# A change to a kernel

A Trainium2 kernel in raw Bass. Each change is traced through the code before it is run; then its result is given, and at the end why.

## The inputs

The reference program's inputs, by name, type and shape:

~~~text
L0_attn_x: float32 [8, 512, 128]
L0_attn_ln_gamma: float32 [128]
L0_attn_ln_beta: float32 [128]
L0_attn_w_qkv: float32 [3072, 128]
L0_attn_w_out: float32 [128, 1024]
L0_attn_b_out: float32 [128]
L0_ffn_w_gate: int32 [384, 128]
L0_ffn_w_up: int32 [384, 128]
L0_ffn_w_down: int32 [128, 384]
~~~

## The kernel

This version passes the check below. Parts that the changes do not touch are left out, as marked.

~~~python
import concourse.bass as bass
from concourse import mybir
from contextlib import ExitStack
def macaron_block_kernel(nc, x, ln_gamma, ln_beta, w_qkv, w_out, b_out, w_gate, w_up, w_down, out):
    fp32, fp32r, bf16, i32 = mybir.dt.float32, mybir.dt.float32r, mybir.dt.bfloat16, mybir.dt.int32
    ALU, ACT, AX = mybir.AluOpType, mybir.ActivationFunctionType, mybir.AxisListType
    P = 128
    BATCH, SEQ, D = x.shape
    assert D == P
    QT = SEQ // P
    INNER = w_out.shape[1]
    DH = 64
    HEADS = INNER // DH
    PAIRS = HEADS // 2
    HID = w_gate.shape[0]
    HJ = HID // P
    assert HJ == 3
    SCALE_INT8 = 1.0 / 127.0
    SM_SCALE = DH ** -0.5
    EPS = 1e-5
    MASKED = -3.0e38
    WJ = 3 * HJ
    NPREP = 13
    POFF = [0, P, 3 * P, 6 * P]
    PCOLS = 10 * P
    TOFF = [P, 5 * P, 8 * P, 10 * P]
    TCOLS = 11 * P
    TGROUPS = [(P, [(0, q) for q in range(4)]),
# ... lines 29 to 33 left out
    with ctx:
        def sb(name, shape, dt=fp32):
            return ctx.enter_context(nc.sbuf_tensor(name, shape, dt))
        def sem(name):
            return ctx.enter_context(nc.semaphore(name))
# ... lines 39 to 42 left out
        minus_half = sb("minus_half", [P, QT])
        gamma = sb("gamma", [P, 1])
        beta = sb("beta", [P, 1])
        bout = sb("bout", [P, 1])
# ... lines 47 to 58 left out
        xa_hi = sb("xa_hi", [P, BATCH * SEQ], fp32r)
        xa_lo = sb("xa_lo", [P, BATCH * SEQ], fp32r)
        KINDS = ("ffn", "attn")
        VAR_EPS = {"ffn": (1.0, EPS), "attn": (1.0 + EPS, EPS * EPS)}
# ... lines 63 to 68 left out
        xn = {k: sb(f"xn_{k}", [P, QT, D]) for k in KINDS}
        xT_hi = sb("xT_hi", [P, SEQ], fp32r)
# ... lines 71 to 73 left out
        h_hi = sb("h_hi", [P, HJ, SEQ], fp32r)
        h_lo = sb("h_lo", [P, HJ, SEQ], fp32r)
        yT = sb("yT", [P, SEQ])
        xa_f = sb("xa_f", [P, SEQ])
        m_st = sb("m_st", [P, 2, 2 * P], fp32r)
        xv = sb("xv", [P, 2, SEQ], fp32r)
        xq = [xT_hi, xT_lo]
# ... lines 81 to 90 left out
        pt_hi = [sb(f"pt_hi{h}", [P, TCOLS], fp32r) for h in range(2)]
        pt_lo = [sb(f"pt_lo{h}", [P, TCOLS], fp32r) for h in range(2)]
        bank = [ctx.enter_context(nc.psum_tensor(f"bank{i}", [P, SEQ], fp32)) for i in range(8)]
        b_xT, b_g, b_u, b_d, b_back, b_xa = bank[0], bank[1:3], bank[3:5], bank[5], bank[6], bank[7]
        b_s01, b_s2, b_s3 = bank[0], bank[1], bank[2]
        b_t = [bank[3], bank[4]]
        b_x = [bank[5], bank[6]]
        b_y = bank[7]
        SBANK = {3: (b_s3, lambda h: 0), 2: (b_s2, lambda h: 0), 1: (b_s01, lambda h: 2 * P), 0: (b_s01, lambda h: h * P)}
        S_ORDER = [(0, 3), (0, 2), (0, 0), (1, 3), (1, 2), (1, 1)]
        E_ORDER = [(0, 3), (0, 2), (0, 1), (0, 0), (1, 0), (1, 3), (1, 2), (1, 1)]
        NS, NE = len(S_ORDER), len(E_ORDER)
        def s_count(n, h, q):
            return NS * n + S_ORDER.index((0, 0) if (h, q) in ((0, 1), (1, 0)) else (h, q)) + 1
        def e_count(n, h, q):
            return NE * n + E_ORDER.index((h, q)) + 1
        s_ld_ffn, s_ld_x0, s_ld_x = sem("ld_ffn"), sem("ld_x0"), sem("ld_x")
        s_ld_attn, s_ld_vec = sem("ld_attn"), sem("ld_vectors")
        s_ident, s_mask, s_zero = sem("ident_ready"), sem("mask_ready"), sem("zeros_ready")
        s_wf = sem("ffn_w_scaled")
        s_pp, s_ph, s_pl = sem("prep_product"), sem("prep_hi"), sem("prep_lo")
# ... lines 112 to 115 left out
        s_xn = {k: sem(f"normed_{k}") for k in KINDS}
        s_nmr = {k: sem(f"minus_mean_rstd_{k}") for k in KINDS}
        s_xT, s_xh, s_xl = sem("xT_psum"), sem("xT_hi"), sem("xT_lo")
        s_gate, s_up, s_silu, s_h = sem("gate"), sem("up"), sem("silu"), sem("h")
        s_hh, s_hl, s_hl1 = sem("h_hi"), sem("h_lo_0_2"), sem("h_lo_1")
        s_dn, s_yT = sem("down"), sem("ffn_yT")
        s_bk, s_x1 = sem("ffn_back"), sem("ffn_added")
        s_xaT, s_xaf, s_xah, s_xal = sem("xa_psum"), sem("xa_f"), sem("xa_hi"), sem("xa_lo")
# ... lines 124 to 126 left out
        s_T, s_phi, s_plo, s_pv = sem("probsT"), sem("pt_hi"), sem("pt_lo"), sem("pv")
        s_y, s_yb, s_fin = sem("attn_yT"), sem("attn_back"), sem("attn_added")
# ... lines 129 to 134 left out
        def seq_slice(t, b):
            return t[:, bass.ds(b * SEQ, SEQ)]
        def tiles(b):
            return xres[:, bass.ds(b * QT, QT), :]
        def attention_loop(eng, pair):
            pair(0, 0, 0, tail=False)
            with eng.Fori(0, BATCH - 1) as b:
                with eng.Fori(0, PAIRS // 2 - 1) as j:
                    pair(1, b, b * PAIRS + 2 * j + 1)
                    pair(0, b, b * PAIRS + 2 * j + 2)
                pair(1, b, b * PAIRS + (PAIRS - 1))
                pair(0, b + 1, b * PAIRS + PAIRS, done=b)
            with eng.Fori(0, PAIRS // 2 - 1) as j:
                pair(1, BATCH - 1, 2 * j + (1 + (BATCH - 1) * PAIRS))
                pair(0, BATCH - 1, 2 * j + (2 + (BATCH - 1) * PAIRS))
            pair(1, BATCH - 1, BATCH * PAIRS - 1, nxt=False)
        def ffn_phase(step, eng, m0, tail_steps):
            attn = tail_steps is not None
            last = BATCH - 1
            step(0, m0, prev=False, prev2=False, attn=attn)
            if attn:
# ... lines 156 to 160 left out
            step(last, m0 + last, nxt=False, nxt2=False, prev2=attn, attn=attn)
            step(last + 1, m0 + last + 1, cur=False, nxt=False, nxt2=False, prev2=attn, attn=attn)
            if attn:
                tail_steps[0]()
                step(last + 2, m0 + last + 2, cur=False, nxt=False, nxt2=False, prev=False)
                tail_steps[1]()
        block = ctx.enter_context(nc.Block())
        @block.sync
        def _(sp):
            sp.dma_start(xres[:, 0:QT, :], x_v[:, 0:QT, :]).then_inc(s_ld_x0, 16)
            wi = wffn_i[:, :].rearrange("p (w d) -> p w d", d=P)
            sp.dma_start(wi[:, 0:HJ, :], w_gate.rearrange("(j p) d -> p j d", p=P)).then_inc(s_ld_ffn, 16)
            sp.dma_start(wffn_i[:, 2 * HID:3 * HID], w_down).then_inc(s_ld_ffn, 16)
            sp.dma_start(xres[:, QT:, :], x_v[:, QT:, :]).then_inc(s_ld_x, 16)
            sp.dma_start(wqkv_sb[:, :, :], w_qkv.rearrange("(r p) d -> p r d", p=P)).then_inc(s_ld_attn, 16)
            sp.dma_start(wo_sb[:, :], w_out).then_inc(s_ld_attn, 16)
            sp.wait_ge(s_pl, NPREP - 2)
            sp.wait_ge(s_xal, BATCH)
            def stage_m(j, n):
                if not isinstance(n, int):
                    sp.wait_ge(s_t, 2 * n)
                sp.dma_start(m_st[:, 0, :].bitcast(fp32), m_hi[:, bass.ds(j * 2 * P, 2 * P)].bitcast(fp32)).then_inc(s_mst, 16)
                sp.dma_start(m_st[:, 1, :].bitcast(fp32), m_lo[:, bass.ds(j * 2 * P, 2 * P)].bitcast(fp32)).then_inc(s_mst, 16)
            def stage_x(b):
                if not isinstance(b, int):
                    sp.wait_ge(s_u, 2 * PAIRS * b)
                sp.dma_start(xv[:, 0, :].bitcast(fp32), seq_slice(xa_hi, b).bitcast(fp32)).then_inc(s_xv, 16)
                sp.dma_start(xv[:, 1, :].bitcast(fp32), seq_slice(xa_lo, b).bitcast(fp32)).then_inc(s_xv, 16)
                if not isinstance(b, int):
                    sp.wait_ge(s_s, NS * PAIRS * b)
                sp.dma_start(xq[0][:, :].bitcast(fp32), seq_slice(xa_hi, b).bitcast(fp32)).then_inc(s_xq, 16)
                sp.dma_start(xq[1][:, :].bitcast(fp32), seq_slice(xa_lo, b).bitcast(fp32)).then_inc(s_xq, 16)
            stage_m(0, 0)
            stage_x(0)
            with sp.Fori(1, PAIRS) as j:
                stage_m(j, j)
            with sp.Fori(1, BATCH) as b:
                stage_m(0, b * PAIRS)
                stage_x(b)
                with sp.Fori(1, PAIRS) as j:
# ... lines 201 to 206 left out
        def _(pool):
# ... lines 208 to 224 left out
            def factors(k, i):
                pool.wait_ge(s_ve[k], i + 1)
                pool.tensor_tensor(rstd[k][:, :], vareps[k][:, :], minus_half[:, :], ALU.pow).then_inc(s_rs[k], 1)
                pool.wait_ge(s_rs[k], i + 1)
                pool.tensor_tensor(nmr[k][:, :], negmean[k][:, :], rstd[k][:, :], ALU.mult).then_inc(s_nmr[k], 1)
            def ffn_step(c, m, cur=True, nxt=True, nxt2=True, prev=True, prev2=True, attn=True):
                if nxt2:
                    pool.wait_ge(s_xn["ffn"], m + 2)
                    factors("ffn", m + 2)
                if cur:
                    pool.wait_ge(s_hh, HJ * m + 2)
                    pool.tensor_tensor(h_lo[:, 1, :], h_f[:, 1, :], h_hi[:, 1, :].bitcast(fp32),
                                       ALU.subtract).then_inc(s_hl1, 1)
                if prev and attn:
                    if prev2:
                        pool.wait_ge(s_xn["attn"], c - 1)
                    factors("attn", c - 1)
                if prev2:
                    pool.wait_ge(s_xah, c - 1)
                    pool.tensor_tensor(seq_slice(xa_lo, c - 2), xa_f[:, :], seq_slice(xa_hi, c - 2).bitcast(fp32),
                                       ALU.subtract).then_inc(s_xal, 1)
            def nothing():
                pass
            factors("ffn", 0)
            pool.wait_ge(s_xn["ffn"], 1)
            factors("ffn", 1)
            ffn_phase(ffn_step, pool, 0, (nothing, nothing))
            def normalise(n, h, q):
                cols = prob[h][:, POFF[q]:POFF[q] + P * (q + 1)]
                pool.wait_ge(s_rc, e_count(n, h, q))
                pool.sem_inc(s_held, 1)
                pool.tensor_scalar(cols, cols, rrec[:, h, q:q + 1], 1.0, ALU.mult, ALU.mult).then_inc(s_nrm, 1)
            with pool.Fori(0, BATCH * PAIRS) as n:
                for h, q in E_ORDER:
                    normalise(n, h, q)
            factors("ffn", BATCH)
            pool.wait_ge(s_xn["ffn"], BATCH + 1)
            factors("ffn", BATCH + 1)
            ffn_phase(ffn_step, pool, BATCH, None)
        @block.scalar
        def _(act):
# ... lines 266 to 274 left out
            def tile_of(chunk):
                return lambda t: xres[:, bass.ds(chunk * QT + t, 1), :].rearrange("p a d -> p (a d)")
            def norm(k, i, src):
                act.wait_ge(s_nmr[k], i + 1)
                for t in range(QT):
                    last = act.activation(xn[k][:, t, :], src(t), ACT.Identity, bias=nmr[k][:, t:t + 1],
                                          scale=rstd[k][:, t:t + 1])
                last.then_inc(s_xn[k], 1)
            def ffn_step(c, m, cur=True, nxt=True, nxt2=True, prev=True, prev2=True, attn=True):
                def hidden(j):
                    act.wait_ge(s_gate, HJ * m + (j + 1))
                    act.activation(silu_g[:, j % 2, :], b_g[j % 2][:, :], ACT.Silu).then_inc(s_silu, 1)
                def hidden_hi(j):
                    act.wait_ge(s_h, HJ * m + (j + 1))
                    act.activation(h_hi[:, j, :], h_f[:, j % 2, :], ACT.Copy).then_inc(s_hh, 1)
                if cur:
                    hidden(0)
                if prev:
                    act.wait_ge(s_dn, m)
                    act.activation(yT[:, :], b_d[:, :], ACT.Copy).then_inc(s_yT, 1)
                if cur:
                    hidden_hi(0)
                    hidden(1)
                if prev2:
                    if not isinstance(c, int) or c > 2:
                        act.wait_ge(s_xaT, c - 2)
                    norm("attn", c - 2, tile_of(c - 2))
                if cur:
                    hidden_hi(1)
                    hidden(2)
                if nxt:
                    act.wait_ge(s_xT, m + 2)
                    act.activation(xT_hi[:, :], b_xT[:, :], ACT.Copy).then_inc(s_xh, 1)
                if cur:
                    hidden_hi(2)
                if nxt2:
                    norm("ffn", m + 2, tile_of(c + 2))
                if prev2:
                    act.wait_ge(s_xaf, c - 1)
                    act.activation(seq_slice(xa_hi, c - 2), xa_f[:, :], ACT.Copy).then_inc(s_xah, 1)
            def prepare_m_wo():
                for i in range(4):
                    act.wait_ge(s_pp, i + 4)
                    act.activation(four_heads(m_hi, i), four(bank[i + 3]), ACT.Copy, scale=SM_SCALE).then_inc(s_ph, 1)
                for i in range(2):
                    act.wait_ge(s_pp, i + 8)
                    act.activation(woT[:, i * SEQ:(i + 1) * SEQ], bank[i][:, :], ACT.Copy).then_inc(s_ph, 1)
            def prepare_n():
                for i in range(4):
                    act.wait_ge(s_pp, i + 10)
                    act.activation(four_heads(n_hi, i), four(bank[i + 3]), ACT.Copy).then_inc(s_ph, 1)
            def first_input(m):
                norm("ffn", m, tile_of(0))
                act.wait_ge(s_xT, m + 1)
                act.activation(xT_hi[:, :], b_xT[:, :], ACT.Copy).then_inc(s_xh, 1)
                norm("ffn", m + 1, tile_of(1))
            first_input(0)
            ffn_phase(ffn_step, act, 0, (prepare_m_wo, prepare_n))
            def pt_split(h, k, groups):
                if groups[0] == 0 and (not isinstance(k, int) or k > 1):
                    act.wait_ge(s_pv, k - 1)
                for g in groups:
                    off, w = TGROUPS[g][0], P * len(TGROUPS[g][1])
                    act.wait_ge(s_T, 3 * k + (g + 1))
                    act.activation(pt_hi[h][:, off:off + w], b_t[g % 2][:, 0:w], ACT.Copy).then_inc(s_phi, 1)
            def softmax(h, n):
                for eh, q in (E_ORDER[0:5] if h == 0 else E_ORDER[5:8]):
                    if not isinstance(n, int) or n > 0:
                        if q == 3:
                            act.wait_ge(s_T, 6 * n - 3 + 3 * h)
                        if (eh, q) == (1, 0):
                            act.wait_ge(s_T, 6 * n - 2)
                    sbank, off = SBANK[q]
                    act.wait_ge(s_max, s_count(n, eh, q))
                    act.activation(prob[eh][:, POFF[q]:POFF[q] + P * (q + 1)],
                                   sbank[:, off(eh):off(eh) + P * (q + 1)],
                                   ACT.Exp, bias=negm[:, eh, q:q + 1], scale=1.0,
                                   accum_out=rsum[:, eh, q:q + 1]).then_inc(s_exp, 1)
            def attn_y(b):
                act.wait_ge(s_pv, HEADS * (b + 1))
                act.activation(yT[:, :], b_y[:, :], ACT.Identity, bias=bout[:, :], scale=1.0).then_inc(s_y, 1)
            def scores_side(m):
                for h in range(2):
                    act.wait_ge(s_t, 2 * m + (h + 1))
                    if not isinstance(m, int) or m > 0:
                        act.wait_ge(s_s, NS * m - (3 if h == 0 else 0))
                    act.activation(t_hi[:, :, h, :], four(b_x[h]), ACT.Copy).then_inc(s_xhi, 1)
            def values_hi(buf, n, i):
# ... lines 363 to 365 left out
            def pair(i, b, n, tail=True, done=None, nxt=True):
                if tail:
                    pt_split(1, 2 * n - 1, (2,))
                softmax(0, n)
                values_hi(i, n, 0)
                values_hi(i, n, 1)
                if done is not None:
                    attn_y(done)
                pt_split(0, 2 * n, (0, 1, 2))
                softmax(1, n)
                if nxt:
                    scores_side(n + 1)
                pt_split(1, 2 * n + 1, (0, 1))
            scores_side(0)
            attention_loop(act, pair)
            pt_split(1, BATCH * HEADS - 1, (2,))
            attn_y(BATCH - 1)
            first_input(BATCH)
            ffn_phase(ffn_step, act, BATCH, None)
        @block.vector
        def _(dve):
            def stats(k, i, src):
                dve.sem_inc(s_held, 1)
                for t in range(QT):
                    last = dve.bn_stats(bnst[k][:, t, :], src(t))
                last.then_inc(s_st[k], 1)
                dve.wait_ge(s_st[k], i + 1)
                dve.sem_inc(s_held, 1)
                for t in range(QT):
                    last = dve.bn_aggr(bnmv[k][:, t, :], bnst[k][:, t, :])
                last.then_inc(s_mv[k], 1)
                dve.wait_ge(s_mv[k], i + 1)
                dve.tensor_scalar(negmean[k][:, :], bnmv[k][:, :, 0], -1.0, None, ALU.mult)
                dve.tensor_scalar(vareps[k][:, :], bnmv[k][:, :, 1], *VAR_EPS[k], ALU.mult, ALU.add).then_inc(s_ve[k], 1)
            def tile_of(chunk):
                return lambda t: xres[:, bass.ds(chunk * QT + t, 1), :].rearrange("p a d -> p (a d)")
            def flat(chunk):
                return tiles(chunk).rearrange("p t d -> p (t d)")
            def input_lo(m):
                dve.wait_ge(s_xh, m + 1)
                dve.tensor_tensor(xT_lo[:, :], b_xT[:, :], xT_hi[:, :].bitcast(fp32), ALU.subtract).then_inc(s_xl, 1)
            def hidden(m, j):
                dve.wait_ge(s_silu, HJ * m + (j + 1))
                dve.wait_ge(s_up, HJ * m + (j + 1))
                if j == 0 and (not isinstance(m, int) or m > 0):
                    dve.wait_ge(s_hl, 2 * m)
                if j == 2:
                    dve.wait_ge(s_hl, 2 * m + 1)
                dve.tensor_tensor(h_f[:, j % 2, :], silu_g[:, j % 2, :], b_u[j % 2][:, :], ALU.mult).then_inc(s_h, 1)
            def hidden_lo(m, j):
                dve.wait_ge(s_hh, HJ * m + (j + 1))
                dve.tensor_tensor(h_lo[:, j, :], h_f[:, j % 2, :], h_hi[:, j, :].bitcast(fp32),
                                  ALU.subtract).then_inc(s_hl, 1)
            def ffn_step(c, m, cur=True, nxt=True, nxt2=True, prev=True, prev2=True, attn=True):
                if cur:
                    hidden(m, 0)
                if nxt2:
                    stats("ffn", m + 2, tile_of(c + 2))
                if cur:
                    hidden_lo(m, 0)
                    hidden(m, 1)
                if prev:
                    dve.wait_ge(s_bk, m)
                    dve.scalar_tensor_tensor(flat(c - 1), b_back[:, :], 0.5, flat(c - 1),
                                             ALU.mult, ALU.add).then_inc(s_x1, 1)
                if cur:
                    hidden(m, 2)
                if nxt:
                    input_lo(m + 1)
                if cur:
                    hidden_lo(m, 2)
                if prev2:
                    if not isinstance(c, int) or c > 2:
                        dve.wait_ge(s_xal, c - 2)
                    dve.wait_ge(s_xaT, c - 1)
                    dve.tensor_scalar(xa_f[:, :], b_xa[:, :], gamma[:, :], beta[:, :],
                                      ALU.mult, ALU.add).then_inc(s_xaf, 1)
                if prev and attn:
                    dve.wait_ge(s_x1, c)
                    stats("attn", c - 1, tile_of(c - 1))
            def prepare_m():
                for i in range(4):
                    dve.wait_ge(s_ph, i + 4)
                    dve.scalar_tensor_tensor(four_heads(m_lo, i), four(bank[i + 3]), SM_SCALE,
                                             four_heads(m_hi, i).bitcast(fp32), ALU.mult, ALU.subtract).then_inc(s_pl, 1)
            def prepare_n():
                for i in range(4):
                    dve.wait_ge(s_ph, i + 10)
                    dve.tensor_tensor(four_heads(n_lo, i), four(bank[i + 3]), four_heads(n_hi, i).bitcast(fp32),
                                      ALU.subtract).then_inc(s_pl, 1)
            dve.wait_ge(s_ld_x0, 16)
            stats("ffn", 0, tile_of(0))
            dve.wait_ge(s_ld_ffn, 48)
            dve.tensor_scalar(wffn_f[:, :], wffn_i[:, :], SCALE_INT8, None, ALU.mult).then_inc(s_wf, 1)
            for i in range(3):
                cols = slice(i * SEQ, min((i + 1) * SEQ, WJ * P))
                dve.wait_ge(s_ph, i + 1)
                dve.tensor_tensor(wffn_lo[:, cols], bank[i + 5][:, 0:cols.stop - cols.start],
                                  wffn_hi[:, cols].bitcast(fp32), ALU.subtract).then_inc(s_pl, 1)
            input_lo(0)
            dve.wait_ge(s_ld_x, 16)
            dve.wait_ge(s_ld_vec, 48)
            stats("ffn", 1, tile_of(1))
            ffn_phase(ffn_step, dve, 0, (prepare_m, prepare_n))
            def pt_split(h, k, groups):
                for g in groups:
                    off, w = TGROUPS[g][0], P * len(TGROUPS[g][1])
                    dve.wait_ge(s_phi, 3 * k + (g + 1))
                    dve.tensor_tensor(pt_lo[h][:, off:off + w], b_t[g % 2][:, 0:w],
                                      pt_hi[h][:, off:off + w].bitcast(fp32), ALU.subtract).then_inc(s_plo, 1)
# ... lines 476 to 483 left out
            def recip(n, h, q):
                dve.wait_ge(s_exp, e_count(n, h, q))
                dve.reciprocal(rrec[:, h, q:q + 1], rsum[:, h, q:q + 1]).then_inc(s_rc, 1)
            def values_lo(buf, n, i):
                rows = slice(2 * i, 2 * i + 2)
                dve.wait_ge(s_xhi, 4 * n + (i + 3))
                dve.tensor_tensor(u_lo[buf][:, rows, :, :].rearrange("p k h d -> p (k h d)"), b_x[i][:, :],
                                  u_hi[buf][:, rows, :, :].rearrange("p k h d -> p (k h d)").bitcast(fp32),
                                  ALU.subtract).then_inc(s_xlo, 1)
# ... lines 493 to 503 left out
                if h == 0:
                    recip(n, 0, 0)
                    recip(n, 1, 0)
            def attn_add(b):
                dve.wait_ge(s_yb, b + 1)
                dve.tensor_tensor(tiles(b).rearrange("p t d -> p (t d)"), b_t[1][:, :],
                                  tiles(b).rearrange("p t d -> p (t d)"), ALU.add).then_inc(s_fin, 1)
            def scores_side(m):
                for h in range(2):
                    dve.wait_ge(s_xhi, 4 * m + (h + 1))
                    dve.tensor_tensor(t_lo[:, :, h, :], four(b_x[h]), t_hi[:, :, h, :].bitcast(fp32),
                                      ALU.subtract).then_inc(s_xlo, 1)
            def pair(i, b, n, tail=True, done=None, nxt=True):
                softmax(0, n, tail)
                values_lo(i, n, 0)
                values_lo(i, n, 1)
                pt_split(0, 2 * n, (0, 1))
                softmax(1, n, True)
                if done is not None:
                    attn_add(done)
                if nxt:
                    scores_side(n + 1)
                pt_split(1, 2 * n + 1, (0, 1))
            scores_side(0)
            attention_loop(dve, pair)
            pt_split(1, BATCH * HEADS - 1, (2,))
            dve.wait_ge(s_fin, BATCH - 1)
            stats("ffn", BATCH, tile_of(0))
            attn_add(BATCH - 1)
            dve.wait_ge(s_fin, BATCH)
            input_lo(BATCH)
            stats("ffn", BATCH + 1, tile_of(1))
            ffn_phase(ffn_step, dve, BATCH, None)
        @block.tensor
        def _(pe):
# ... lines 539 to 549 left out
            def transpose4(dst, src):
                for t in range(QT):
                    last = pe.transpose(dst[:, t * P:(t + 1) * P], src(t), ident[:, :])
                return last
            def ffn_input(m):
                pe.wait_ge(s_xn["ffn"], m + 1)
                transpose4(b_xT, lambda t: xn["ffn"][:, t, :]).then_inc(s_xT, 1)
            def ffn_w(part, j):
                cols = slice((part * HJ + j) * P, (part * HJ + j + 1) * P)
                return wffn_hi[:, cols], wffn_lo[:, cols]
            def gate_up(m, j):
                if j == 0 and (not isinstance(m, int) or m > 0):
                    pe.wait_ge(s_h, HJ * m)
                if j == 2:
                    pe.wait_ge(s_h, HJ * m + 1)
                split_product(b_g[j % 2][:, :], ffn_w(0, j), (xT_hi[:, :], xT_lo[:, :])).then_inc(s_gate, 1)
                split_product(b_u[j % 2][:, :], ffn_w(1, j), (xT_hi[:, :], xT_lo[:, :])).then_inc(s_up, 1)
            def down(m, j):
                if j == 1:
                    pe.wait_ge(s_hl1, m + 1)
                else:
                    pe.wait_ge(s_hl, 2 * m + (1 if j == 0 else 2))
                last = split_product(b_d[:, :], ffn_w(2, j), (h_hi[:, j, :], h_lo[:, j, :]),
                                     start=j == 0, stop=j == HJ - 1)
                if j == HJ - 1:
                    last.then_inc(s_dn, 1)
            def ffn_step(c, m, cur=True, nxt=True, nxt2=True, prev=True, prev2=True, attn=True):
                if cur:
                    pe.wait_ge(s_xl, m + 1)
                    gate_up(m, 0)
                if prev:
                    down(m - 1, 2)
                if cur:
                    gate_up(m, 1)
                if prev:
                    pe.wait_ge(s_yT, m)
                    transpose4(b_back, lambda t: yT[:, t * P:(t + 1) * P]).then_inc(s_bk, 1)
                if cur:
                    gate_up(m, 2)
                if nxt:
                    ffn_input(m + 1)
                if cur:
                    down(m, 0)
                if prev2:
                    pe.wait_ge(s_xn["attn"], c - 1)
                    if not isinstance(c, int) or c > 2:
                        pe.wait_ge(s_xaf, c - 2)
                    transpose4(b_xa, lambda t: xn["attn"][:, t, :]).then_inc(s_xaT, 1)
                if cur:
                    down(m, 1)
            def head_rows(part, head):
# ... lines 601 to 603 left out
            def prepare_m_wo():
                pe.wait_ge(s_x1, BATCH)
                pe.wait_ge(s_ld_attn, 32)
                for i in range(4):
                    for k, head in enumerate(heads_of(i)):
                        last = pe.matmul(bank[i + 3][:, k * P:(k + 1) * P], head_rows(1, head), head_rows(0, head),
                                         start=True, stop=True)
                    last.then_inc(s_pp, 1)
                for i in range(2):
                    for k in range(4):
                        last = pe.transpose(bank[i][:, k * P:(k + 1) * P],
                                            wo_sb[:, (4 * i + k) * P:(4 * i + k + 1) * P], ident[:, :])
                    last.then_inc(s_pp, 1)
            def prepare_n():
                pe.wait_ge(s_ph, 9)
                for i in range(4):
                    pe.wait_ge(s_pl, i + 4)
                    for k, head in enumerate(heads_of(i)):
                        half = slice(DH * (head % 2), DH * (head % 2) + DH)
                        last = pe.matmul(bank[i + 3][:, k * P:(k + 1) * P], head_rows(2, head),
                                         woT[half, (head // 2) * P:(head // 2 + 1) * P], start=True, stop=True)
                    last.then_inc(s_pp, 1)
            ffn_input(0)
            pe.wait_ge(s_pl, 3)
            ffn_phase(ffn_step, pe, 0, (prepare_m_wo, prepare_n))
            pe.wait_ge(s_xal, BATCH)
            pe.wait_ge(s_pl, NPREP - 2)
            pe.wait_ge(s_mask, 3)
            pe.wait_ge(s_zero, 6)
            def transpose_probs(h, k, groups, done=None):
                for g in groups:
                    if g == 0:
# ... lines 636 to 696 left out
                        last = split_product(b_x[i][:, (kt % 2) * 2 * P:(kt % 2 + 1) * 2 * P],
                                             (xv[:, 0, rows], xv[:, 1, rows]), (n_hi[:, cols], n_lo[:, cols]))
                    last.then_inc(s_u, 1)
            def attn_back():
                transpose4(b_t[1], lambda t: yT[:, t * P:(t + 1) * P]).then_inc(s_yb, 1)
            def scores_side(b, m):
                pe.wait_ge(s_mst, 32 * (m + 1))
                for h in range(2):
                    if not isinstance(m, int) or m > 0:
                        pe.wait_ge(s_xlo, 4 * m - 1 + h)
                    cols = slice(h * P, (h + 1) * P)
                    split_product(b_x[h][:, :], (m_st[:, 0, cols], m_st[:, 1, cols]),
                                  (seq_slice(xa_hi, b), seq_slice(xa_lo, b))).then_inc(s_t, 1)
            def pair(i, b, n, tail=True, done=None, nxt=True):
# ... lines 711 to 720 left out
                scores(1, b, n, (1,))
                if done is not None:
                    pe.wait_ge(s_plo, 6 * n + 2)
                    pe.wait_ge(s_y, done + 1)
                    attn_back()
                if nxt:
                    scores_side((n + 1) // PAIRS, n + 1)
                probs_values(0, 2 * n, i, n, first=done is not None or not tail, done=done)
                transpose_probs(1, 2 * n + 1, (0, 1), done)
            scores_side(0, 0)
            attention_loop(pe, pair)
            k = BATCH * HEADS - 1
            transpose_probs(1, k, (2,))
            probs_values(1, k, 1, BATCH * PAIRS - 1, last_of_seq=True)
            ffn_input(BATCH)
            pe.wait_ge(s_y, BATCH)
            attn_back()
            ffn_phase(ffn_step, pe, BATCH, None)
_INS = ['L0_attn_x', 'L0_attn_ln_gamma', 'L0_attn_ln_beta', 'L0_attn_w_qkv', 'L0_attn_w_out', 'L0_attn_b_out',
        'L0_ffn_w_gate', 'L0_ffn_w_up', 'L0_ffn_w_down']
def kernel(**inputs):
# ... lines 742 to 747 left out
    for name in _INS:
        a = _np.ascontiguousarray(inputs[name])
        arrays[f"in_{name}_dram"] = a
        args.append(nc.dram_tensor(f"in_{name}_dram", a.shape, _mybir.dt.from_np(a.dtype), kind="ExternalInput").ap())
    shape = arrays["in_L0_attn_x_dram"].shape
    args.append(nc.dram_tensor("out_0_dram", shape, _mybir.dt.float32, kind="ExternalOutput").ap())
# ... lines 754 to 757 left out
~~~

## The check

Each version is built for the chip and then run in the instruction-level simulator with its race detector on. The run must end, and the outputs must be finite and agree with the reference within bounds. A version can fail by a data race, a semaphore race, a deadlock, NaN or inf, wrong values, a read of memory that it has not written, or a refusal by the build. The simulator fills memory that was never written with NaN and refuses most reads of bytes that still belong to an earlier tile. The race detector takes semaphore waits and drains, with what follows from them, as order. Queue order serves between TensorE's matmuls and transposes, except in the row-tile case below; on another engine it does not order a compute instruction's write after an earlier compute instruction's read, whatever the distance. It also counts as data races, when nothing orders them, two engines on one PSUM bank and 32-partition quadrant, reads included; two matmuls from different row tiles of one tiling mode into one bank and quadrant; and two Pool instructions in which different Q7 cores both read or both write the same 16 partitions, the cores being counted from each operand's start partition. A wait on an engine's compute instruction covers its earlier compute instructions. Most reads of SBUF or PSUM bytes last written under another tensor's name are refused, padding included.

## Change 1, to the kernel above

~~~diff
--- before.py
+++ after.py
@@ -74,6 +74,7 @@
         h_hi = sb("h_hi", [P, HJ, SEQ], fp32r)
         h_lo = sb("h_lo", [P, HJ, SEQ], fp32r)
         yT = sb("yT", [P, SEQ])
+        table = sb("table", [P, 1])
         xa_f = sb("xa_f", [P, SEQ])
         m_st = sb("m_st", [P, 2, 2 * P], fp32r)
         xv = sb("xv", [P, 2, SEQ], fp32r)
@@ -91,7 +92,7 @@
         pt_hi = [sb(f"pt_hi{h}", [P, TCOLS], fp32r) for h in range(2)]
         pt_lo = [sb(f"pt_lo{h}", [P, TCOLS], fp32r) for h in range(2)]
         bank = [ctx.enter_context(nc.psum_tensor(f"bank{i}", [P, SEQ], fp32)) for i in range(8)]
-        b_xT, b_g, b_u, b_d, b_back, b_xa = bank[0], bank[1:3], bank[3:5], bank[5], bank[6], bank[7]
+        b_xT, b_g, b_d, b_back, b_u, b_xa = bank[0], bank[1:3], bank[3], bank[4], bank[5:7], bank[7]
         b_s01, b_s2, b_s3 = bank[0], bank[1], bank[2]
         b_t = [bank[3], bank[4]]
         b_x = [bank[5], bank[6]]
@@ -148,8 +149,8 @@
                 pair(1, BATCH - 1, 2 * j + (1 + (BATCH - 1) * PAIRS))
                 pair(0, BATCH - 1, 2 * j + (2 + (BATCH - 1) * PAIRS))
             pair(1, BATCH - 1, BATCH * PAIRS - 1, nxt=False)
-        def ffn_phase(step, eng, m0, tail_steps):
-            attn = tail_steps is not None
+        def ffn_phase(step, eng, m0, prepare):
+            attn = prepare is not None
             last = BATCH - 1
             step(0, m0, prev=False, prev2=False, attn=attn)
             if attn:
@@ -161,9 +162,7 @@
             step(last, m0 + last, nxt=False, nxt2=False, prev2=attn, attn=attn)
             step(last + 1, m0 + last + 1, cur=False, nxt=False, nxt2=False, prev2=attn, attn=attn)
             if attn:
-                tail_steps[0]()
-                step(last + 2, m0 + last + 2, cur=False, nxt=False, nxt2=False, prev=False)
-                tail_steps[1]()
+                prepare()
         block = ctx.enter_context(nc.Block())
         @block.sync
         def _(sp):
@@ -174,26 +173,31 @@
             sp.dma_start(xres[:, QT:, :], x_v[:, QT:, :]).then_inc(s_ld_x, 16)
             sp.dma_start(wqkv_sb[:, :, :], w_qkv.rearrange("(r p) d -> p r d", p=P)).then_inc(s_ld_attn, 16)
             sp.dma_start(wo_sb[:, :], w_out).then_inc(s_ld_attn, 16)
-            sp.wait_ge(s_pl, NPREP - 2)
-            sp.wait_ge(s_xal, BATCH)
             def stage_m(j, n):
                 if not isinstance(n, int):
                     sp.wait_ge(s_t, 2 * n)
+                else:
+                    sp.wait_ge(s_pl, 7)
                 sp.dma_start(m_st[:, 0, :].bitcast(fp32), m_hi[:, bass.ds(j * 2 * P, 2 * P)].bitcast(fp32)).then_inc(s_mst, 16)
                 sp.dma_start(m_st[:, 1, :].bitcast(fp32), m_lo[:, bass.ds(j * 2 * P, 2 * P)].bitcast(fp32)).then_inc(s_mst, 16)
             def stage_x(b):
                 if not isinstance(b, int):
                     sp.wait_ge(s_u, 2 * PAIRS * b)
+                else:
+                    sp.wait_ge(s_xal, 1)
                 sp.dma_start(xv[:, 0, :].bitcast(fp32), seq_slice(xa_hi, b).bitcast(fp32)).then_inc(s_xv, 16)
                 sp.dma_start(xv[:, 1, :].bitcast(fp32), seq_slice(xa_lo, b).bitcast(fp32)).then_inc(s_xv, 16)
                 if not isinstance(b, int):
                     sp.wait_ge(s_s, NS * PAIRS * b)
+                else:
+                    sp.wait_ge(s_up, HJ * BATCH)
                 sp.dma_start(xq[0][:, :].bitcast(fp32), seq_slice(xa_hi, b).bitcast(fp32)).then_inc(s_xq, 16)
                 sp.dma_start(xq[1][:, :].bitcast(fp32), seq_slice(xa_lo, b).bitcast(fp32)).then_inc(s_xq, 16)
             stage_m(0, 0)
             stage_x(0)
             with sp.Fori(1, PAIRS) as j:
                 stage_m(j, j)
+            sp.wait_ge(s_xal, BATCH)
             with sp.Fori(1, BATCH) as b:
                 stage_m(0, b * PAIRS)
                 stage_x(b)
@@ -227,11 +231,15 @@
                 pool.tensor_tensor(rstd[k][:, :], vareps[k][:, :], minus_half[:, :], ALU.pow).then_inc(s_rs[k], 1)
                 pool.wait_ge(s_rs[k], i + 1)
                 pool.tensor_tensor(nmr[k][:, :], negmean[k][:, :], rstd[k][:, :], ALU.mult).then_inc(s_nmr[k], 1)
+            def attn_lo(i):
+                pool.wait_ge(s_xah, i + 1)
+                pool.tensor_tensor(seq_slice(xa_lo, i), xa_f[:, :], seq_slice(xa_hi, i).bitcast(fp32),
+                                   ALU.subtract).then_inc(s_xal, 1)
             def ffn_step(c, m, cur=True, nxt=True, nxt2=True, prev=True, prev2=True, attn=True):
                 if nxt2:
                     pool.wait_ge(s_xn["ffn"], m + 2)
                     factors("ffn", m + 2)
-                if cur:
+                if cur and attn:
                     pool.wait_ge(s_hh, HJ * m + 2)
                     pool.tensor_tensor(h_lo[:, 1, :], h_f[:, 1, :], h_hi[:, 1, :].bitcast(fp32),
                                        ALU.subtract).then_inc(s_hl1, 1)
@@ -240,24 +248,24 @@
                         pool.wait_ge(s_xn["attn"], c - 1)
                     factors("attn", c - 1)
                 if prev2:
-                    pool.wait_ge(s_xah, c - 1)
-                    pool.tensor_tensor(seq_slice(xa_lo, c - 2), xa_f[:, :], seq_slice(xa_hi, c - 2).bitcast(fp32),
-                                       ALU.subtract).then_inc(s_xal, 1)
-            def nothing():
-                pass
+                    attn_lo(c - 2)
             factors("ffn", 0)
             pool.wait_ge(s_xn["ffn"], 1)
             factors("ffn", 1)
-            ffn_phase(ffn_step, pool, 0, (nothing, nothing))
+            ffn_phase(ffn_step, pool, 0, lambda: attn_lo(BATCH - 1))
             def normalise(n, h, q):
                 cols = prob[h][:, POFF[q]:POFF[q] + P * (q + 1)]
                 pool.wait_ge(s_rc, e_count(n, h, q))
                 pool.sem_inc(s_held, 1)
                 pool.tensor_scalar(cols, cols, rrec[:, h, q:q + 1], 1.0, ALU.mult, ALU.mult).then_inc(s_nrm, 1)
-            with pool.Fori(0, BATCH * PAIRS) as n:
+            with pool.Fori(0, BATCH * PAIRS - 1) as n:
                 for h, q in E_ORDER:
                     normalise(n, h, q)
+            for h, q in E_ORDER[0:5]:
+                normalise(BATCH * PAIRS - 1, h, q)
             factors("ffn", BATCH)
+            for h, q in E_ORDER[5:]:
+                normalise(BATCH * PAIRS - 1, h, q)
             pool.wait_ge(s_xn["ffn"], BATCH + 1)
             factors("ffn", BATCH + 1)
             ffn_phase(ffn_step, pool, BATCH, None)
@@ -280,7 +288,23 @@
                     last = act.activation(xn[k][:, t, :], src(t), ACT.Identity, bias=nmr[k][:, t:t + 1],
                                           scale=rstd[k][:, t:t + 1])
                 last.then_inc(s_xn[k], 1)
+            def input_hi(m):
+                act.wait_ge(s_xT, m + 1)
+                act.activation(xT_hi[:, :], b_xT[:, :], ACT.Copy).then_inc(s_xh, 1)
+            def attn_norm(i):
+                if not isinstance(i, int) or i > 0:
+                    act.wait_ge(s_xaT, i)
+                norm("attn", i, tile_of(i))
+            def attn_hi(i):
+                act.wait_ge(s_xaf, i + 1)
+                act.activation(seq_slice(xa_hi, i), xa_f[:, :], ACT.Copy).then_inc(s_xah, 1)
+            def attn_y(b):
+                act.wait_ge(s_pv, HEADS * (b + 1))
+                act.activation(yT[:, :], b_y[:, :], ACT.Identity, bias=bout[:, :], scale=1.0).then_inc(s_y, 1)
+            def load_table(func):
+                act.activation(table[:, :], minus_half[:, 0:1], func)
             def ffn_step(c, m, cur=True, nxt=True, nxt2=True, prev=True, prev2=True, attn=True):
+                last_phase_begins = isinstance(m, int) and m == BATCH and not attn
                 def hidden(j):
                     act.wait_ge(s_gate, HJ * m + (j + 1))
                     act.activation(silu_g[:, j % 2, :], b_g[j % 2][:, :], ACT.Silu).then_inc(s_silu, 1)
@@ -289,29 +313,29 @@
                     act.activation(h_hi[:, j, :], h_f[:, j % 2, :], ACT.Copy).then_inc(s_hh, 1)
                 if cur:
                     hidden(0)
+                if last_phase_begins:
+                    attn_y(BATCH - 1)
                 if prev:
                     act.wait_ge(s_dn, m)
                     act.activation(yT[:, :], b_d[:, :], ACT.Copy).then_inc(s_yT, 1)
                 if cur:
                     hidden_hi(0)
                     hidden(1)
+                if last_phase_begins:
+                    norm("ffn", BATCH + 1, tile_of(1))
                 if prev2:
-                    if not isinstance(c, int) or c > 2:
-                        act.wait_ge(s_xaT, c - 2)
-                    norm("attn", c - 2, tile_of(c - 2))
+                    attn_norm(c - 2)
                 if cur:
                     hidden_hi(1)
                     hidden(2)
                 if nxt:
-                    act.wait_ge(s_xT, m + 2)
-                    act.activation(xT_hi[:, :], b_xT[:, :], ACT.Copy).then_inc(s_xh, 1)
+                    input_hi(m + 1)
                 if cur:
                     hidden_hi(2)
                 if nxt2:
                     norm("ffn", m + 2, tile_of(c + 2))
                 if prev2:
-                    act.wait_ge(s_xaf, c - 1)
-                    act.activation(seq_slice(xa_hi, c - 2), xa_f[:, :], ACT.Copy).then_inc(s_xah, 1)
+                    attn_hi(c - 2)
             def prepare_m_wo():
                 for i in range(4):
                     act.wait_ge(s_pp, i + 4)
@@ -323,13 +347,18 @@
                 for i in range(4):
                     act.wait_ge(s_pp, i + 10)
                     act.activation(four_heads(n_hi, i), four(bank[i + 3]), ACT.Copy).then_inc(s_ph, 1)
-            def first_input(m):
-                norm("ffn", m, tile_of(0))
-                act.wait_ge(s_xT, m + 1)
-                act.activation(xT_hi[:, :], b_xT[:, :], ACT.Copy).then_inc(s_xh, 1)
-                norm("ffn", m + 1, tile_of(1))
-            first_input(0)
-            ffn_phase(ffn_step, act, 0, (prepare_m_wo, prepare_n))
+            def prepare():
+                prepare_m_wo()
+                attn_norm(BATCH - 1)
+                load_table(ACT.Exp)
+                prepare_n()
+                attn_hi(BATCH - 1)
+            norm("ffn", 0, tile_of(0))
+            act.wait_ge(s_zero, 6)
+            load_table(ACT.Silu)
+            input_hi(0)
+            norm("ffn", 1, tile_of(1))
+            ffn_phase(ffn_step, act, 0, prepare)
             def pt_split(h, k, groups):
                 if groups[0] == 0 and (not isinstance(k, int) or k > 1):
                     act.wait_ge(s_pv, k - 1)
@@ -350,9 +379,6 @@
                                    sbank[:, off(eh):off(eh) + P * (q + 1)],
                                    ACT.Exp, bias=negm[:, eh, q:q + 1], scale=1.0,
                                    accum_out=rsum[:, eh, q:q + 1]).then_inc(s_exp, 1)
-            def attn_y(b):
-                act.wait_ge(s_pv, HEADS * (b + 1))
-                act.activation(yT[:, :], b_y[:, :], ACT.Identity, bias=bout[:, :], scale=1.0).then_inc(s_y, 1)
             def scores_side(m):
                 for h in range(2):
                     act.wait_ge(s_t, 2 * m + (h + 1))
@@ -375,28 +401,36 @@
                 softmax(1, n)
                 if nxt:
                     scores_side(n + 1)
+                else:
+                    norm("ffn", BATCH, tile_of(0))
+                    load_table(ACT.Silu)
                 pt_split(1, 2 * n + 1, (0, 1))
             scores_side(0)
             attention_loop(act, pair)
+            input_hi(BATCH)
             pt_split(1, BATCH * HEADS - 1, (2,))
-            attn_y(BATCH - 1)
-            first_input(BATCH)
             ffn_phase(ffn_step, act, BATCH, None)
         @block.vector
         def _(dve):
-            def stats(k, i, src):
+            def stats_tiles(k, src):
                 dve.sem_inc(s_held, 1)
                 for t in range(QT):
                     last = dve.bn_stats(bnst[k][:, t, :], src(t))
                 last.then_inc(s_st[k], 1)
+            def stats_merge(k, i):
                 dve.wait_ge(s_st[k], i + 1)
                 dve.sem_inc(s_held, 1)
                 for t in range(QT):
                     last = dve.bn_aggr(bnmv[k][:, t, :], bnst[k][:, t, :])
                 last.then_inc(s_mv[k], 1)
+            def stats_end(k, i):
                 dve.wait_ge(s_mv[k], i + 1)
                 dve.tensor_scalar(negmean[k][:, :], bnmv[k][:, :, 0], -1.0, None, ALU.mult)
                 dve.tensor_scalar(vareps[k][:, :], bnmv[k][:, :, 1], *VAR_EPS[k], ALU.mult, ALU.add).then_inc(s_ve[k], 1)
+            def stats(k, i, src):
+                stats_tiles(k, src)
+                stats_merge(k, i)
+                stats_end(k, i)
             def tile_of(chunk):
                 return lambda t: xres[:, bass.ds(chunk * QT + t, 1), :].rearrange("p a d -> p (a d)")
             def flat(chunk):
@@ -415,34 +449,53 @@
             def hidden_lo(m, j):
                 dve.wait_ge(s_hh, HJ * m + (j + 1))
                 dve.tensor_tensor(h_lo[:, j, :], h_f[:, j % 2, :], h_hi[:, j, :].bitcast(fp32),
-                                  ALU.subtract).then_inc(s_hl, 1)
+                                  ALU.subtract).then_inc(s_hl1 if j == 1 else s_hl, 1)
+            def attn_add(b):
+                dve.wait_ge(s_yb, b + 1)
+                dve.tensor_tensor(flat(b), b_t[1][:, :], flat(b), ALU.add).then_inc(s_fin, 1)
+            def attn_input(i):
+                if not isinstance(i, int) or i > 0:
+                    dve.wait_ge(s_xal, i)
+                dve.wait_ge(s_xaT, i + 1)
+                dve.tensor_scalar(xa_f[:, :], b_xa[:, :], gamma[:, :], beta[:, :],
+                                  ALU.mult, ALU.add).then_inc(s_xaf, 1)
             def ffn_step(c, m, cur=True, nxt=True, nxt2=True, prev=True, prev2=True, attn=True):
+                last_phase_begins = isinstance(m, int) and m == BATCH and not attn
                 if cur:
                     hidden(m, 0)
                 if nxt2:
-                    stats("ffn", m + 2, tile_of(c + 2))
+                    stats_tiles("ffn", tile_of(c + 2))
                 if cur:
                     hidden_lo(m, 0)
+                if nxt2:
+                    stats_merge("ffn", m + 2)
+                if cur:
                     hidden(m, 1)
+                if nxt2:
+                    stats_end("ffn", m + 2)
+                if last_phase_begins:
+                    attn_add(BATCH - 1)
                 if prev:
                     dve.wait_ge(s_bk, m)
                     dve.scalar_tensor_tensor(flat(c - 1), b_back[:, :], 0.5, flat(c - 1),
                                              ALU.mult, ALU.add).then_inc(s_x1, 1)
+                if prev and attn:
+                    dve.wait_ge(s_x1, c)
+                    stats_tiles("attn", tile_of(c - 1))
+                if cur and not attn:
+                    hidden_lo(m, 1)
                 if cur:
                     hidden(m, 2)
                 if nxt:
                     input_lo(m + 1)
+                if prev and attn:
+                    stats_merge("attn", c - 1)
                 if cur:
                     hidden_lo(m, 2)
+                if prev and attn:
+                    stats_end("attn", c - 1)
                 if prev2:
-                    if not isinstance(c, int) or c > 2:
-                        dve.wait_ge(s_xal, c - 2)
-                    dve.wait_ge(s_xaT, c - 1)
-                    dve.tensor_scalar(xa_f[:, :], b_xa[:, :], gamma[:, :], beta[:, :],
-                                      ALU.mult, ALU.add).then_inc(s_xaf, 1)
-                if prev and attn:
-                    dve.wait_ge(s_x1, c)
-                    stats("attn", c - 1, tile_of(c - 1))
+                    attn_input(c - 2)
             def prepare_m():
                 for i in range(4):
                     dve.wait_ge(s_ph, i + 4)
@@ -466,7 +519,11 @@
             dve.wait_ge(s_ld_x, 16)
             dve.wait_ge(s_ld_vec, 48)
             stats("ffn", 1, tile_of(1))
-            ffn_phase(ffn_step, dve, 0, (prepare_m, prepare_n))
+            def prepare():
+                prepare_m()
+                prepare_n()
+                attn_input(BATCH - 1)
+            ffn_phase(ffn_step, dve, 0, prepare)
             def pt_split(h, k, groups):
                 for g in groups:
                     off, w = TGROUPS[g][0], P * len(TGROUPS[g][1])
@@ -504,10 +561,6 @@
                 if h == 0:
                     recip(n, 0, 0)
                     recip(n, 1, 0)
-            def attn_add(b):
-                dve.wait_ge(s_yb, b + 1)
-                dve.tensor_tensor(tiles(b).rearrange("p t d -> p (t d)"), b_t[1][:, :],
-                                  tiles(b).rearrange("p t d -> p (t d)"), ALU.add).then_inc(s_fin, 1)
             def scores_side(m):
                 for h in range(2):
                     dve.wait_ge(s_xhi, 4 * m + (h + 1))
@@ -515,6 +568,9 @@
                                       ALU.subtract).then_inc(s_xlo, 1)
             def pair(i, b, n, tail=True, done=None, nxt=True):
                 softmax(0, n, tail)
+                if not nxt:
+                    dve.wait_ge(s_fin, BATCH - 1)
+                    stats("ffn", BATCH, tile_of(0))
                 values_lo(i, n, 0)
                 values_lo(i, n, 1)
                 pt_split(0, 2 * n, (0, 1))
@@ -526,12 +582,8 @@
                 pt_split(1, 2 * n + 1, (0, 1))
             scores_side(0)
             attention_loop(dve, pair)
+            input_lo(BATCH)
             pt_split(1, BATCH * HEADS - 1, (2,))
-            dve.wait_ge(s_fin, BATCH - 1)
-            stats("ffn", BATCH, tile_of(0))
-            attn_add(BATCH - 1)
-            dve.wait_ge(s_fin, BATCH)
-            input_lo(BATCH)
             stats("ffn", BATCH + 1, tile_of(1))
             ffn_phase(ffn_step, dve, BATCH, None)
         @block.tensor
@@ -558,6 +610,8 @@
                 cols = slice((part * HJ + j) * P, (part * HJ + j + 1) * P)
                 return wffn_hi[:, cols], wffn_lo[:, cols]
             def gate_up(m, j):
+                if j == 0:
+                    pe.wait_ge(s_xl, m + 1)
                 if j == 0 and (not isinstance(m, int) or m > 0):
                     pe.wait_ge(s_h, HJ * m)
                 if j == 2:
@@ -573,16 +627,28 @@
                                      start=j == 0, stop=j == HJ - 1)
                 if j == HJ - 1:
                     last.then_inc(s_dn, 1)
+            def attn_back(b):
+                pe.wait_ge(s_y, b + 1)
+                transpose4(b_t[1], lambda t: yT[:, t * P:(t + 1) * P]).then_inc(s_yb, 1)
+            def attn_input(i):
+                pe.wait_ge(s_xn["attn"], i + 1)
+                if not isinstance(i, int) or i > 0:
+                    pe.wait_ge(s_xaf, i)
+                transpose4(b_xa, lambda t: xn["attn"][:, t, :]).then_inc(s_xaT, 1)
             def ffn_step(c, m, cur=True, nxt=True, nxt2=True, prev=True, prev2=True, attn=True):
-                if cur:
-                    pe.wait_ge(s_xl, m + 1)
+                last_phase_begins = isinstance(m, int) and m == BATCH and not attn
+                if cur and not last_phase_begins:
                     gate_up(m, 0)
                 if prev:
                     down(m - 1, 2)
                 if cur:
                     gate_up(m, 1)
+                if last_phase_begins:
+                    attn_back(BATCH - 1)
                 if prev:
                     pe.wait_ge(s_yT, m)
+                    if isinstance(m, int) and m == BATCH + 1:
+                        pe.wait_ge(s_fin, BATCH)
                     transpose4(b_back, lambda t: yT[:, t * P:(t + 1) * P]).then_inc(s_bk, 1)
                 if cur:
                     gate_up(m, 2)
@@ -591,10 +657,7 @@
                 if cur:
                     down(m, 0)
                 if prev2:
-                    pe.wait_ge(s_xn["attn"], c - 1)
-                    if not isinstance(c, int) or c > 2:
-                        pe.wait_ge(s_xaf, c - 2)
-                    transpose4(b_xa, lambda t: xn["attn"][:, t, :]).then_inc(s_xaT, 1)
+                    attn_input(c - 2)
                 if cur:
                     down(m, 1)
             def head_rows(part, head):
@@ -625,8 +688,11 @@
                     last.then_inc(s_pp, 1)
             ffn_input(0)
             pe.wait_ge(s_pl, 3)
-            ffn_phase(ffn_step, pe, 0, (prepare_m_wo, prepare_n))
-            pe.wait_ge(s_xal, BATCH)
+            def prepare():
+                prepare_m_wo()
+                prepare_n()
+                attn_input(BATCH - 1)
+            ffn_phase(ffn_step, pe, 0, prepare)
             pe.wait_ge(s_pl, NPREP - 2)
             pe.wait_ge(s_mask, 3)
             pe.wait_ge(s_zero, 6)
@@ -697,9 +763,8 @@
                         last = split_product(b_x[i][:, (kt % 2) * 2 * P:(kt % 2 + 1) * 2 * P],
                                              (xv[:, 0, rows], xv[:, 1, rows]), (n_hi[:, cols], n_lo[:, cols]))
                     last.then_inc(s_u, 1)
-            def attn_back():
-                transpose4(b_t[1], lambda t: yT[:, t * P:(t + 1) * P]).then_inc(s_yb, 1)
             def scores_side(b, m):
+                pe.wait_ge(s_xal, b + 1)
                 pe.wait_ge(s_mst, 32 * (m + 1))
                 for h in range(2):
                     if not isinstance(m, int) or m > 0:
@@ -721,20 +786,18 @@
                 scores(1, b, n, (1,))
                 if done is not None:
                     pe.wait_ge(s_plo, 6 * n + 2)
-                    pe.wait_ge(s_y, done + 1)
-                    attn_back()
+                    attn_back(done)
                 if nxt:
                     scores_side((n + 1) // PAIRS, n + 1)
                 probs_values(0, 2 * n, i, n, first=done is not None or not tail, done=done)
                 transpose_probs(1, 2 * n + 1, (0, 1), done)
             scores_side(0, 0)
             attention_loop(pe, pair)
+            ffn_input(BATCH)
             k = BATCH * HEADS - 1
             transpose_probs(1, k, (2,))
+            gate_up(BATCH, 0)
             probs_values(1, k, 1, BATCH * PAIRS - 1, last_of_seq=True)
-            ffn_input(BATCH)
-            pe.wait_ge(s_y, BATCH)
-            attn_back()
             ffn_phase(ffn_step, pe, BATCH, None)
 _INS = ['L0_attn_x', 'L0_attn_ln_gamma', 'L0_attn_ln_beta', 'L0_attn_w_qkv', 'L0_attn_w_out', 'L0_attn_b_out',
         'L0_ffn_w_gate', 'L0_ffn_w_up', 'L0_ffn_w_down']
~~~

### Trace

1. The diff, in its order.
   - `table` [P,1] is added.
   - Banks are renumbered: `b_d`=3, `b_back`=4, `b_u`=5 and 6. `b_xT`=0, `b_g`=1 and 2, and `b_xa`=7 stay.
   - `ffn_phase` takes one `prepare()`. The extra tail step goes away.
   - SP: the two waits at the top become `s_pl` 7, `s_xal` 1, `s_up` HJ*BATCH, and later `s_xal` BATCH.
   - Pool: `attn_lo` is factored out, the `h_lo` column 1 work runs only in phase one, and the last pair's normalisation is split around `factors("ffn", BATCH)`.
   - ACT: helpers, `load_table`, early `norm` and `input_hi`, and `attn_y` moved into the first step of phase two.
   - DVE: `stats` is cut into `stats_tiles`, `stats_merge` and `stats_end` and spread through the step. `attn_input` moves last. `hidden_lo(m, 1)` runs in phase two. `attn_add(BATCH-1)` moves.
   - PE: `gate_up(BATCH, 0)`, `ffn_input(BATCH)` and `attn_back` move. `scores_side` waits `s_xal` b+1.

2. Left out: part of `ffn_phase`, and parts of `pair`, `softmax`, `scores`, `probs_values` and others. The `ffn_step` bodies of Pool, ACT, DVE and PE are printed whole, and so are the calls for c = last and c = last+1.

3. `table`: does ACT read `minus_half` before it is written? `norm("ffn", 0)` waits for `s_nmr`, raised after Pool has itself used `minus_half` in `pow`. That wait covers Pool's earlier instructions, so the fill of `minus_half` is ordered if Pool makes it. The filling lines are not shown.

4. Banks at `prepare`. PE starts with `pe.wait_ge(s_x1, BATCH)`. The last `s_x1` follows `s_bk`, which follows `s_yT`, so the readers of `b_d` (3) and `b_back` (4) are done. DVE's reads of `b_u` (5, 6) are earlier on the queue that raised `s_x1`. `scores_side(0, 0)` writes banks 5 and 6 after `s_pl` 11 (3+4+4), which follows the reads made in `prepare_n`. The renumbering holds here.

5. SP. `s_pl` 7 is 3 weight splits plus 4 of `prepare_m`, so `m_hi` and `m_lo` are complete. `s_xal` 1 covers slice 0 of `xa_hi` and `xa_lo`. `s_up` HJ*BATCH means every phase-one `gate_up` has finished, so overwriting `xT_hi` and `xT_lo` through `xq` is ordered.

6. Early second phase. `gate_up(BATCH, 0)` writes banks 1 and 5. It waits `s_xl` BATCH+1, raised by `input_lo(BATCH)`, which waits `s_xh` after ACT's last softmax. `values_lo` precedes it on DVE. Both banks' readers are covered. `ffn_input(BATCH)` writes bank 0 after `s_xn["ffn"]` BATCH+1, raised by the norm that follows `softmax(1, n)` on ACT. That is covered too.

7. Phase two `h_f[:, 1, :]`: DVE reads it in `hidden_lo(m, 1)` and overwrites it in `hidden(m+1, 1)`. PE's `down(m, 1)` waits `s_hl1` m+1 before `gate_up(m+1, 1)`, whose `s_up` the writer awaits. Ordered. The removed `s_fin` BATCH wait on DVE is replaced in effect: PE waits `s_hl1` BATCH+1, which comes after `attn_add`, before DVE's next `hidden` can pass.

8. The spread attention statistics. Pool's `factors("attn", i)` reads `vareps["attn"]` and `negmean["attn"]`, single buffers. DVE's `stats_end("attn", i+1)` overwrites both. What orders the write after the reads?
   - Before the change, `stats("attn", c - 1, ...)` stood after `dve.wait_ge(s_xaT, c - 1)`. That count comes from PE after `s_xn["attn"]` c-1, which ACT raises after `s_nmr["attn"]` c-1, which Pool raises at the end of `factors("attn", c-2)`. The wait protected the buffers.
   - Now `stats_end("attn", c - 1)` stands before `attn_input(c - 2)`, which holds that wait.

9. A middle step, cur=True. `hidden_lo(m, 2)` comes before `stats_end` and waits `s_hh` 3m+3. ACT raises that in `hidden_hi(2)`, after `attn_norm(c - 2)` has waited `s_nmr["attn"]` c-1. So the factors of c-2 are done. Middle steps are ordered by this other route. Step c = last has cur=True and is ordered likewise.

10. Step last+1, c = BATCH, cur=False. Take BATCH=4 for the numbers; the argument needs only c = m = BATCH. DVE runs, in order: wait `s_bk` 4, add, wait `s_x1` 4, `stats_tiles`, `stats_merge`, `stats_end("attn", 3)`, and then `attn_input(2)`. No `hidden_lo` exists in this step. The only cross-engine wait before `stats_end` is `s_bk` 4.
    - `s_bk` 4 needs `s_yT` 4. ACT raises that at `if prev:`, before `attn_norm(2)` in the same step. So ACT's wait on `s_nmr["attn"]` 3 comes later and is not covered. ACT's latest covered wait there is `s_nmr["attn"]` 2, from step 3.
    - PE before it: `down(3, 2)` waits `s_hl` 8, and `down(3, 1)` waits `s_hl1` 4. Pool raises `s_hl1` 4 in step 3 before its `factors("attn", 2)`, so that count does not cover the factors. `attn_input(1)` on PE needs `s_xn["attn"]` 2, hence only `factors("attn", 1)`.

11. Could another count on DVE cover it? In step 3 DVE's `attn_input(1)` waits `s_xal` 1 and `s_xaT` 2. `s_xal` 2 is the first Pool count after `factors("attn", 2)` apart from `s_rs` and `s_nmr`, and DVE waits for it only in `attn_input(2)`, after `stats_end`. DVE's `s_st` and `s_mv` waits are on its own instructions. `factors` waits `s_ve` 3, which gives only write before read.

12. So in step last+1, Pool's reads in `pool.tensor_tensor(rstd[k]..., vareps[k]...)` and `pool.tensor_tensor(nmr[k]..., negmean[k]...)` for i = BATCH-2 have no order against DVE's writes of the same bytes for i = BATCH-1. The Trainium skill's overview page states that the engines run in parallel and synchronise only through semaphores. The same DVE pass rewrites `bnmv`; its earlier reader is DVE itself, covered through `s_xaf` 2, ACT's `attn_hi(1)`, `s_yT` and `s_bk`. That part closes.

13. Remaining places: does the tail deadlock? ACT's `attn_norm(3)` needs `s_xaT` 3 and Pool's factors of 3, both reachable from step 4. Then PE's `attn_input(3)`, DVE's, `attn_hi(3)` and Pool's `attn_lo(3)` follow in turn. No cycle. In the last pair Pool's first five normalisations precede `factors("ffn", BATCH)`, and DVE's statistics come before `values_lo`. The printed lines show no cycle there.

14. Weighing. The one fault found is the unordered pair on `vareps["attn"]` and `negmean["attn"]` in step last+1. In practice the Pool reads would probably finish first, so values would likely stay right, but a detector that works from waits should report the pair. It lies in the first phase, ahead of the attention part. The forecast is a data race.

Verdict before the run: it fails with a data race (chance of passing: 6 in 100).

### Result

The version failed with a data race.

~~~text
RaceCondition: Single-core race (core 0)
WRITE(negmean_attn) without proper synchronization with prior op READ(negmean_attn) which is Pool instruction #59, but this WRITE is only synchronized with Pool instructions through #57.
Prior Instruction I-286 :  PL TensorTensor wait:S[rstd_attn]>=7 out=[dt.float32@nmr_attn_set:[[4, 128], [1, 4]]] in=[dt.float32@negmean_attn_set:[[4, 128], [1, 4]], dt.float32@rstd_attn_set:[[4, 128], [1, 4]]] op=AluOpType.mult  update:S[minus_mean_rstd_attn]++1
Current Instruction I-1930 : DVE TensorScalarPtr wait:S[meanvar_attn]>=8 out=[dt.float32@negmean_attn_set:[[4, 128], [1, 4]]] in=[dt.float32@bnmv_attn_set:[[8, 128], [2, 4]], -1] op0=AluOpType.mult reverse0=False op1=AluOpType.bypass reverse1=False apply_transpose=False is_tensor_scalar_addr=False is_scalar_tensor_tensor=False is_tensor_tensor_scan=False negate_second_output=False 
~~~

## Trying a fix

Step 10 found this: read #59 is Pool's nmr product in `factors("attn", 6)`, the write DVE's `stats_end("attn", 7)`; BATCH is 8. The same slip: `stats_end("ffn", BATCH + 2)` precedes any wait covering `factors("ffn", BATCH + 1)`, since `norm("ffn", BATCH + 1)` follows ACT's `hidden(1)`. `stats_end` needs Pool's count.

~~~diff
--- before.py
+++ after.py
@@ -426,4 +426,6 @@
             def stats_end(k, i):
                 dve.wait_ge(s_mv[k], i + 1)
+                if not isinstance(i, int) or i > 0:
+                    dve.wait_ge(s_nmr[k], i)
                 dve.tensor_scalar(negmean[k][:, :], bnmv[k][:, :, 0], -1.0, None, ALU.mult)
                 dve.tensor_scalar(vareps[k][:, :], bnmv[k][:, :, 1], *VAR_EPS[k], ALU.mult, ALU.add).then_inc(s_ve[k], 1)
~~~

Count i of `s_nmr[k]` is raised by the second product of `factors(k, i - 1)`, so it covers Pool's reads of both `vareps` and `negmean`, for both kinds. Pool reaches that count from statistics and norms of earlier steps, and in the last pair after normalisations whose reciprocals precede it on DVE, so no cycle appears. The risk left is another fault behind this one, in the rearranged transition or in left-out lines. Chance of passing: 82 in 100.

The patched version passed the check.

The pass confirms that waiting for `s_nmr[k]` i removes the reported race; the patched version was not run on a chip. It is a cure: the order asked for is the one the single buffers need, and the spread statistics stay. It gives up any overlap of `stats_end` with Pool's previous factors. The `ffn` pair was never reported and not tested alone; from the printed lines the same wait closes it, and they show no further place to mend.

## Why change 1 failed

The deciding rule, from the Trainium skill's overview, is that engines run in parallel and synchronise only through semaphores. In the passing kernel `stats("attn", c - 1, ...)` stood after `dve.wait_ge(s_xaT, c - 1)`, which follows `s_xn["attn"]` and so `s_nmr["attn"]`. For `ffn`, the passing kernel ran `norm("ffn", m + 1, tile_of(1))` in `first_input`, ahead of the phase's first `hidden(0)`, so the `s_silu` waits covered Pool's reads. A chip may overwrite a mean still to be read; not run there.

The trace in hindsight. Steps 10 to 12 decided it, and BATCH is 8. Step 14 counted one fault; from the printed lines the `ffn` buffers had a second unordered pair at the start of phase two, which no step traced.

Step 7 is false in "before DVE's next `hidden` can pass": the next one after `attn_add` is `hidden(BATCH, 2)`, whose `s_up` 3·BATCH+3 comes from `gate_up(BATCH, 2)`, issued before `down(BATCH, 1)`. The `hidden` held back is that of the following step. PE's wait for `s_hl1` BATCH+1, in `down(BATCH, 1)`, guards the later `b_back` transpose.

Step 3 rested on left-out filling lines. The patched version's pass settles in the simulator the doubts on `table`, the renumbered banks and the tail. Step 14's "Pool reads would probably finish first" stays a guess, not run.

To carry over. When a statistics chain is split and moved ahead of a wait that also guarded its single buffers, list the reads that wait covered, and trace the replacement route in the first and drain steps too, where a moved `norm` or `cur=False` takes away what carried it.
